# A change to a kernel

A Trainium2 kernel in raw Bass. Each change is traced through the code before it is run; then its result is given, and at the end why.

## The inputs

The reference program's inputs, by name, type and shape:

~~~text
x: float32 [16, 100, 1024]
ctx_4096: float32 [16, 361, 1024]
L0_xattn_Wq: float32 [1024, 4096]
L0_xattn_Wk: float32 [1024, 512]
L0_xattn_Wv: float32 [1024, 512]
L0_xattn_Wo: float32 [4096, 1024]
L0_ffn_c1_w: float32 [16, 1024]
L0_ffn_c2_w: float32 [3584, 16]
L0_ffn_w1: float32 [3584, 1024]
L0_ffn_w2t: float32 [3584, 1024]
~~~

## The kernel

This version passes the check below. Parts that the changes do not touch are left out, as marked.

~~~python
from contextlib import ExitStack
import concourse.bass as bass
from concourse import mybir
ALU = mybir.AluOpType
ACT = mybir.ActivationFunctionType
AX = mybir.AxisListType
F32 = mybir.dt.float32
F32R = mybir.dt.float32r
BF16 = mybir.dt.bfloat16
P = 128
EPS = 1e-5
PAIRS = ((0, 0), (0, 1), (1, 0))
def product(pe, out, left, right, chunks):
    for c in range(chunks):
        for a, b in PAIRS:
            last = pe.matmul(out, left(a, c), right(b, c),
                             start=(c == 0 and (a, b) == PAIRS[0]),
                             stop=(c == chunks - 1 and (a, b) == PAIRS[-1]))
    return last
def make_identity(nc, ident, ident_bf, made):
    with nc.Block() as block:
        @block.gpsimd
        def _(pool):
            pool.memset(ident[:, :], 0.0).then_inc(made, 1)
            pool.wait_ge(made, 1)
            pool.affine_select(out=ident[:, :], in_=ident[:, :], compare_op=ALU.not_equal, fill=1.0,
                               base=0, pattern=[[-1, P]], channel_multiplier=1).then_inc(made, 1)
            pool.wait_ge(made, 2)
            pool.tensor_copy(ident_bf[:, :], ident[:, :]).then_inc(made, 1)
def normalise(nc, sem, name, source, xt, ident):
    batches, rows, hidden = source.shape
    chunks = hidden // P
# ... lines 33 to 38 left out
    high, low = sem(name + "_high"), sem(name + "_low")
    waited = sem(name + "_waited")
    STEPS = 9
    with ExitStack() as mem:
        def sb(n, shape, dt=F32):
            return mem.enter_context(nc.sbuf_tensor(f"{name}_{n}", shape, dt))
# ... lines 45 to 48 left out
        turned_ps = [mem.enter_context(nc.psum_tensor(f"{name}_ps{i}", [P, chunks, P], F32)) for i in range(G)]
        block = mem.enter_context(nc.Block())
        def over_groups(eng, body):
            with eng.Fori(0, groups // 2 - 1) as i:
                for q in range(2):
                    body(2 * i + q, i, q, True)
            for q in range(2):
                body(groups - 2 + q, groups // 2 - 1, q, q == 0)
        def of_batch(b):
            return slice(b * rows, b * rows + rows) if isinstance(b, int) else bass.ds(b * rows, rows)
        @block.sync
        def _(sp):
            def load(b, q, t):
                sp.dma_start(raw[q][:rows, t, :],
                             source[bass.ds(b, 1)].rearrange("a r n -> (a r) n")).then_inc(landed[q][t], 16)
            for b in range(2 * G):
                load(b, b // G, b % G)
            with sp.Fori(0, groups // 2 - 1) as i:
                for q in range(2):
                    for t in range(G):
                        sp.wait_ge(turned, G * (2 * i + q) + t + 1)
                        sp.sem_inc(waited, 1)
                        load(G * (2 * i + q + 2) + t, q, t)
        @block.vector
        def _(dve):
            def statistics(g, k, q):
                for t in range(G):
                    dve.wait_ge(landed[q][t], 16 * (k + 1))
                    for c in range(2):
                        last = dve.bn_stats(stats[q][:rows, t, c, :], raw[q][:rows, t, c * half:(c + 1) * half])
                last.then_inc(step, 1)
                dve.wait_ge(step, STEPS * g + 1)
                dve.sem_inc(waited, 1)
                for t in range(G):
                    last = dve.bn_aggr(moments[q][:rows, t, :], stats[q][:rows, t, :, :])
                last.then_inc(step, 1)
            def inverse(g, q, s):
                v = [small[q][:rows, n, :] for n in range(7)]
                dve.wait_ge(rooted if s == 1 else step, g + 1 if s == 1 else STEPS * g + 2 + s)
                if s == 0:
                    dve.tensor_scalar(v[0], moments[q][:rows, :, 1], EPS, None, ALU.add).then_inc(step, 1)
# ... lines 90 to 95 left out
                elif s == 4:
                    dve.tensor_scalar(v[3], v[4], -0.5, 1.5, ALU.mult, ALU.add).then_inc(step, 1)
# ... lines 98 to 102 left out
            def low_part(g, t):
                b = G * g + t
                dve.wait_ge(high, b + 1)
                dve.tensor_tensor(xt[:, 1, :, of_batch(b)], turned_ps[t][:, :, :rows],
                                  xt[:, 0, :, of_batch(b)].bitcast(F32), ALU.subtract).then_inc(low, 1)
            def body(g, k, q, more):
                if more:
                    statistics(g + 1, k + q, 1 - q)
                    inverse(g + 1, 1 - q, 0)
                for t in range(G):
                    low_part(g, t)
                    if more:
                        inverse(g + 1, 1 - q, t + 1)
                if more:
                    inverse(g + 1, 1 - q, 5)
                    inverse(g + 1, 1 - q, 6)
# ... lines 119 to 121 left out
            over_groups(dve, body)
        @block.scalar
        def _(act):
# ... lines 125 to 127 left out
            def high_part(g, t):
                b = G * g + t
                act.wait_ge(turned, b + 1)
                act.activation(xt[:, 0, :, of_batch(b)], turned_ps[t][:, :, :rows], ACT.Copy).then_inc(high, 1)
            def body(g, k, q, more):
                act.wait_ge(step, STEPS * (g + 1))
                for t in range(G):
                    act.activation(raw[q][:rows, t, :], raw[q][:rows, t, :], ACT.Identity,
                                   scale=small[q][:rows, 5, t:t + 1],
                                   bias=small[q][:rows, 6, t:t + 1]).then_inc(ready, 1)
                high_part(g, 0)
                if more:
                    root(g + 1, 1 - q)
                for t in range(1, G):
                    high_part(g, t)
            root(0, 0)
            over_groups(act, body)
        @block.tensor
        def _(pe):
            def turn(g, q, t):
                pe.wait_ge(ready, G * g + t + 1)
                for c in range(chunks):
                    last = pe.transpose(turned_ps[t][:, c, :rows], raw[q][:rows, t, c * P:(c + 1) * P],
                                        ident[:rows, :rows])
                last.then_inc(turned, 1)
            for t in range(G):
                turn(0, 0, t)
            for t in range(G):
                pe.wait_ge(low, t + 1)
                turn(1, 1, t)
            with pe.Fori(0, groups // 2 - 1) as i:
                for q in range(2):
                    for t in range(G):
                        pe.wait_ge(low, G * (2 * i + q + 1) + t + 1)
                        turn(2 * i + q + 2, q, t)
def project_queries(nc, sem, wq, kv_sources, wkv, xt, q_dram, xt_dram, scale, batches, rows):
    hidden = wq.shape[0]
    chunks = hidden // P
    heads = q_dram.shape[2]
    tokens = batches * rows
    tiles, width = 4, tokens // 4
    landed = [sem(f"wq_landed{i}") for i in range(2)]
    high, low = sem("wq_high"), sem("wq_low")
    summed = sem("q_summed")
    out_act, out_dve = sem("q_out_act"), sem("q_out_dve")
    stage_free, saved = [sem(f"q_stage_free{i}") for i in range(2)], sem("xt_saved")
    with ExitStack() as mem:
        def sb(n, shape, dt=F32):
            return mem.enter_context(nc.sbuf_tensor(n, shape, dt))
        raw = [sb(f"wq_raw{i}", [P, chunks, P]) for i in range(2)]
        w = [sb(f"wq_parts{i}", [P, 2, chunks, P], F32R) for i in range(2)]
        stage = [sb(f"q_stage{i}", [P, tokens]) for i in range(2)]
        acc = mem.enter_context(nc.psum_tensor("q_acc", [P, 2, tiles, 512], F32))
        block = mem.enter_context(nc.Block())
# ... lines 182 to 189 stand in the diff
                at = slice(h * P, (h + 1) * P) if isinstance(h, int) else bass.ds(h * P, P)
                sp.dma_start(raw[p][:, :, :], wq_v[:, :, at]).then_inc(landed[p], 16)
            def store(h, p):
                sp.wait_ge(out_act, 2 * h + 2 + 4)
                sp.wait_ge(out_dve, 2 * h + 2 + 4)
                sp.dma_start(q_v[bass.ds(h, 1)].rearrange("a d b r -> (a d) b r"),
# ... lines 196 to 210 stand in the diff
                        "(c p) n -> p c n", p=P)[:, :, at:at + P]).then_inc(landed[n % 2], 16)
                if q == 0:
                    store(heads - 2, 0)
# ... lines 214 to 226 stand in the diff
                act.wait_ge(landed[p], 16 * (k + 1))
                act.activation(w[p][:, 0], raw[p][:, :, :], ACT.Copy).then_inc(high, 1)
            def evacuate(k, p):
                h = 2 * k + p
                act.wait_ge(stage_free[p], 16 * (k + 1))
                for t in (0, 2):
                    act.wait_ge(summed, tiles * h + t + 1)
                    act.activation(stage[p][:, t * width:(t + 1) * width], acc[:, p, t, :width], ACT.Copy,
                                   scale=scale).then_inc(out_act, 1)
            split(0, 0)
            split(0, 1)
            with act.Fori(0, heads // 2 - 1) as i:
                for p in range(2):
                    evacuate(i, p)
# ... lines 241 to 247 stand in the diff
                evacuate(heads // 2 - 1, q)
        @block.vector
        def _(dve):
            def split(k, p):
                dve.wait_ge(high, 2 * k + p + 1)
                dve.tensor_tensor(w[p][:, 1], raw[p][:, :, :], w[p][:, 0].bitcast(F32),
                                  ALU.subtract).then_inc(low, 1)
            def evacuate(k, p):
                h = 2 * k + p
                dve.wait_ge(stage_free[p], 16 * (k + 1))
                for t in (1, 3):
                    dve.wait_ge(summed, tiles * h + t + 1)
                    dve.tensor_scalar(stage[p][:, t * width:(t + 1) * width], acc[:, p, t, :width], scale, None,
                                      ALU.mult).then_inc(out_dve, 1)
            split(0, 0)
            split(0, 1)
            with dve.Fori(0, heads // 2 - 1) as i:
                for p in range(2):
# ... lines 266 to 272 stand in the diff
                                      wkv[:, weight, 0, :, at:at + P].bitcast(F32), ALU.subtract).then_inc(low, 1)
                evacuate(heads // 2 - 1, q)
        @block.tensor
        def _(pe):
            with pe.Fori(0, heads // 2) as i:
                for p in range(2):
                    h = 2 * i + p
                    pe.wait_ge(low, h + 1)
                    for t in range(tiles):
                        pe.wait_ge(out_act if t % 2 == 0 else out_dve, 2 * h + t // 2 + 1)
                        product(pe, acc[:, p, t, :width], lambda a, c: w[p][:, a, c, :],
                                lambda a, c: xt[:, a, c, t * width:(t + 1) * width], chunks).then_inc(summed, 1)
def attend(nc, sem, ctx, xt_dram, q_dram, wkv, o_dram, ident):
    batches, keys_ctx, hidden = ctx.shape
    _, d, heads, rows = q_dram.shape
    groups = wkv.shape[4] // d
    per = heads // groups
    chunks = hidden // P
    kv = keys_ctx + rows
    kvp = kv + kv % 2
    row_chunks = [(c * P, min(P, keys_ctx - c * P)) for c in range((keys_ctx + P - 1) // P)]
# ... lines 294 to 296 left out
    cols = per * rows
    half = cols // 2
    tile = 116
    tiles = [(t * tile, min(tile, cols - t * tile)) for t in range((cols + tile - 1) // tile)]
    NT = len(tiles)
    N = groups * NT
    SB, TB, OB, KB, RB, LAG = 2, 2, 2, 2, 4, 3
    FIRST = chunks + groups
    USES = NC + chunks + groups
    half_at = [max(t for t, (a, _) in enumerate(tiles) if a < half) + 1, NT]
# ... lines 307 to 311 left out
    products = chunks * len(PAIRS)
# ... lines 313 to 320 left out
    def ended(i, more):
        out = [x // products for x in v_work(i) if x % products == products - 1]
        if more:
            if 0 <= i - T_FIRST < chunks:
                out.append(NC + i - T_FIRST)
            g, pieces = k_work(i)
            if products - 1 in pieces:
                out.append(NC + chunks + g)
        return out
    assert NC * P <= 512 and tile * NC <= 512 and FIRST % KB == 0 and USES % KB == 0 and N % RB == 0
# ... lines 331 to 339 left out
    cleared, waited = sem("attend_cleared"), sem("attend_waited")
    with ExitStack() as mem:
        def sb(n, shape, dt=F32):
            return mem.enter_context(nc.sbuf_tensor(n, shape, dt))
# ... lines 344 to 347 left out
        q_raw = [sb(f"q_raw{i}", [P, cols]) for i in range(2)]
        q = [sb(f"q_parts{i}", [P, 2, cols], F32R) for i in range(2)]
        probs = sb("probs", [P, RB, NC * P])
        pt = sb("pt", [P, 2, NC, cols], F32R)
        o = [sb(f"o_stage{i}", [P, cols]) for i in range(2)]
# ... lines 353 to 356 left out
        turned = mem.enter_context(nc.psum_tensor("turned", [P, TB, 512], F32))
        outs = mem.enter_context(nc.psum_tensor("outs", [P, OB, 512], F32))
        kvb = mem.enter_context(nc.psum_tensor("kvb", [P, KB, 512], F32))
# ... lines 360 to 368 left out
        def part_of(u, part, dt):
            if u >= NC + chunks:
                return kt[:, part, u - NC - chunks, :].bitcast(dt)
            if u >= NC:
                return hst[:, part, u - NC, :keys_ctx].bitcast(dt)
            return v[:kv_chunks[u][1], part, u, :].bitcast(dt)
# ... lines 375 to 377 left out
        def _(sp):
            def load_ctx(b):
                rows_b = ctx[bass.ds(b, 1)].rearrange("a r n -> (a r) n")
# ... lines 381 to 383 left out
            def load_latents(b):
                for part in range(2):
                    sp.dma_start(hst[:, part, :, keys_ctx:kv].bitcast(F32),
                                 xt_dram[part, :, :, bass.ds(b * rows, rows)]).then_inc(lat_landed, 16)
            def load_q(b, g):
                sp.dma_start(q_raw[g % 2][:, :],
                             q_v[g, bass.ds(b, 1)].rearrange("a d n -> (a d) n")).then_inc(q_landed[g % 2], 16)
            def store_o(b, g):
                sp.wait_ge(o_out, 2 * (groups * b + g + 1) + OB)
                sp.dma_start(o_v[g, bass.ds(b, 1)].rearrange("a d h r -> (a d) h r"),
                             o[g % 2][:, :].rearrange("p (h r) -> p h r", h=per)).then_inc(o_free[g % 2], 16)
# ... lines 395 to 422 left out
        def _(pool):
            pool.memset(hst[:, :, :, kv:].bitcast(F32), 0.0).then_inc(cleared, 1)
            pool.memset(probs[:, :, :], 0.0).then_inc(cleared, 1)
            pool.sem_inc(kv_free, KB)
            pool.sem_inc(o_out, OB)
            pool.sem_inc(o_free[0], 16)
            pool.sem_inc(o_free[1], 16)
            def split_q(b, g, part, h):
                at = slice(h * half, (h + 1) * half)
                if part == 0 and h == 0:
                    pool.wait_ge(q_landed[g % 2], 16 * (groups // 2 * b + g // 2 + 1))
                    pool.sem_inc(waited, 1)
                if part == 0:
                    pool.tensor_scalar(q[g % 2][:, 0, at], q_raw[g % 2][:, at], 1.0, 1.0,
                                       ALU.mult, ALU.mult).then_inc(q_high, 1)
                else:
                    pool.wait_ge(q_high, 2 * (groups * b + g) + h + 1)
                    pool.tensor_tensor(q[g % 2][:, 1, at], q_raw[g % 2][:, at], q[g % 2][:, 0, at].bitcast(F32),
                                       ALU.subtract).then_inc(q_split, 1)
            def batch(b, more):
                for i in range(N):
                    g, t = divmod(i, NT)
                    n = tiles[t][1]
                    pool.wait_ge(inverted, N * b + i + 1)
                    pool.sem_inc(waited, 1)
# ... lines 448 to 455 left out
            for h in range(2):
                for part in range(2):
                    split_q(0, 0, part, h)
# ... lines 459 to 462 left out
        def _(pe):
            def take(b, u):
                pe.wait_ge(kv_free, FIRST + USES * b + u + 1)
            def turn_ctx(c):
                u = NC + c
                for r, (a, n) in enumerate(row_chunks):
                    last = pe.transpose(kvb[:, u % KB, a:a + n], ctx_raw[:n, r, c * P:(c + 1) * P], ident[:n, :n])
                last.then_inc(kv_full, 1)
            def sum_keys(b, g, pieces):
                u = NC + chunks + g
                for x in pieces:
                    c, (a, e) = x // len(PAIRS), PAIRS[x % len(PAIRS)]
# ... lines 475 to 480 left out
            def sum_values(b, pieces):
                for y in pieces:
                    k, x = divmod(y, products)
                    at, n = kv_chunks[k]
                    c, (a, e) = x // len(PAIRS), PAIRS[x % len(PAIRS)]
# ... lines 486 to 491 left out
            def score(b, i):
                g, t = divmod(i, NT)
                at, n = tiles[t]
# ... lines 495 to 500 left out
            def turn(b, i):
                n = tiles[i % NT][1]
# ... lines 503 to 505 left out
                for k in range(NC):
                    last = pe.transpose(turned[:, i % TB, k * tile:k * tile + n],
                                        probs[:n, i % RB, k * P:(k + 1) * P], ident[:n, :n])
                last.then_inc(pt_full, 1)
            def weigh(b, g, h, s):
                for x in portion(NC * len(PAIRS), PARTS, s):
                    k, (a, e) = x // len(PAIRS), PAIRS[x % len(PAIRS)]
# ... lines 513 to 516 left out
                    mm = pe.matmul(outs[:, h, :half], v[:n, a, k, g * P:(g + 1) * P],
                                   pt[:n, e, k, h * half:(h + 1) * half],
                                   start=(x == 0), stop=(x == NC * len(PAIRS) - 1))
# ... lines 520 to 522 left out
            def batch(b, more):
                for i in range(STEPS):
# ... lines 525 to 542 left out
                    if more:
                        g, pieces = k_work(i)
# ... lines 545 to 562 left out
        def _(act):
            def high_part(b, u):
                act.wait_ge(kv_full, FIRST + USES * b + u + 1)
                act.activation(part_of(u, 0, F32R), bank_of(u), ACT.Copy).then_inc(kv_high, 1)
            def batch(b, more):
                for i in range(STEPS + 1):
                    j = i - LAG
                    if 0 <= j < N:
                        at, n = tiles[j % NT]
                        act.wait_ge(pt_full, N * b + j + 1)
                        act.activation(pt[:, 0, :, at:at + n], turned_tile(j, n), ACT.Copy).then_inc(pt_high, 1)
# ... lines 574 to 590 left out
        def _(dve):
            def low_part(b, u):
                dve.wait_ge(kv_high, FIRST + USES * b + u + 1)
                dve.tensor_tensor(part_of(u, 1, F32R), bank_of(u), part_of(u, 0, F32),
                                  ALU.subtract).then_inc(kv_free, 1)
            def batch(b, more):
                for i in range(STEPS + 1):
# ... lines 598 to 613 left out
                    if 0 <= j < N:
                        at, n = tiles[j % NT]
                        dve.wait_ge(pt_high, N * b + j + 1)
                        dve.tensor_tensor(pt[:, 1, :, at:at + n], turned_tile(j, n),
                                          pt[:, 0, :, at:at + n].bitcast(F32), ALU.subtract).then_inc(pt_low, 1)
# ... lines 619 to 643 left out
def gate_weights(nc, sem, rank, inter, c1_raw, c2_raw, landed, x1t, c1t, c2s, zs, ident):
    hidden = c1_raw.shape[1]
    chunks, blocks = hidden // P, inter // P
    starts = GATE_STARTS
    K = starts[-1] + rank
    tokens = x1t.shape[3]
    width = tokens // 4
    per = 4
# ... lines 652 to 654 left out
    with ExitStack() as mem:
        banks = mem.enter_context(nc.psum_tensor("gate_banks", [P, 8, 512], F32))
# ... lines 657 to 661 left out
        def _(pe):
            pe.wait_ge(landed, 32 * len(starts))
            for h in range(2):
                for c in range(4):
                    last = pe.transpose(banks[:, h, c * P:(c + 1) * P],
                                        c1_raw[:, (4 * h + c) * P:(4 * h + c + 1) * P], ident[:, :])
                last.then_inc(full, 1)
            for r in range(rounds):
                if 2 + r >= 8:
                    pe.wait_ge(done, r - 5)
                for k in range(per):
                    last = pe.transpose(banks[:, (2 + r) % 8, k * P:(k + 1) * P], c2_raw[:, per * r + k, :], ident[:, :])
                last.then_inc(full, 1)
# ... lines 675 to 679 left out
        def _(act):
            for h in range(2):
                act.wait_ge(full, h + 1)
                act.activation(c1t[:, 0, 4 * h:4 * h + 4, :], banks[:, h, :].rearrange("p (c n) -> p c n", c=4),
                               ACT.Copy).then_inc(high, 1)
            for r in range(rounds):
                act.wait_ge(full, 3 + r)
                act.activation(c2s[:, r * 512:(r + 1) * 512], banks[:K, (2 + r) % 8, :], ACT.Copy).then_inc(high, 1)
            act.wait_ge(cleared, 1)
            for t in range(4):
                act.wait_ge(full, 3 + rounds + t)
                act.activation(zs[:, t * width:(t + 1) * width], banks[:K, 1 + t, :width], ACT.Copy).then_inc(high, 1)
        @block.vector
        def _(dve):
            for h in range(2):
                dve.wait_ge(high, h + 1)
                dve.tensor_tensor(c1t[:, 1, 4 * h:4 * h + 4, :], banks[:, h, :].rearrange("p (c n) -> p c n", c=4),
                                  c1t[:, 0, 4 * h:4 * h + 4, :].bitcast(F32), ALU.subtract).then_inc(done, 1)
            for r in range(rounds):
                low = slice(starts[1], starts[1] + rank)
                at = slice(r * 512, (r + 1) * 512)
                dve.wait_ge(high, 3 + r)
                dve.tensor_tensor(c2s[low, at], banks[low, (2 + r) % 8, :], c2s[low, at].bitcast(F32),
                                  ALU.subtract).then_inc(done, 1)
            for t in range(4):
                low = slice(starts[2], K)
                at = slice(t * width, (t + 1) * width)
                dve.wait_ge(high, 3 + rounds + t)
                dve.tensor_tensor(zs[low, at], banks[low, 1 + t, :width], zs[low, at].bitcast(F32),
                                  ALU.subtract).then_inc(done, 1)
def hidden_layer(nc, sem, w1, x1t, c2s, zs, h_dram, ident, ident_bf, sparsity):
    inter, hidden = w1.shape
    chunks, blocks = hidden // P, inter // P
    pairs = blocks // 2
    tokens = x1t.shape[3]
    tiles = 4
    width = tokens // tiles
    tt = zs.shape[1] // P
    tail = tokens - (tt - 1) * P
    per = 2 * P // sparsity
    picks = [(a, min(4, tt - a)) for a in range(0, tt, 4)]
    NP = len(picks)
    parts = ((0, 8), (8, tt - 8))
    landed, turned = [sem(f"w1_landed{i}") for i in range(2)], sem("w1_turned")
    high, low = sem("w1_high"), sem("w1_low")
    gated, compared, masked, step = sem("gated"), sem("compared"), sem("masked"), sem("mask_step")
    mask_turned, mask_out = sem("mask_turned"), sem("mask_out")
    summed, h_out, made = sem("h_summed"), sem("h_out"), sem("keys_made")
    stored = [sem(f"h_stored{i}") for i in range(2)]
    waited = sem("gate_waited")
    with ExitStack() as mem:
        def sb(n, shape, dt=F32):
            return mem.enter_context(nc.sbuf_tensor("hid_" + n, shape, dt))
        raw = [sb(f"raw{i}", [P, hidden]) for i in range(2)]
        w = [sb(f"w{i}", [P, 2, chunks, P], F32R) for i in range(2)]
        top = sb("top", [P, tt * per])
        lead = sb("lead", [P, tt * per])
        keys = sb("keys", [P, sparsity])
        key_bf = sb("key_bf", [P, sparsity], BF16)
        equal = sb("equal", [P, tt * per, sparsity], BF16)
        mask = [sb(f"mask{i}", [P, tt * per, sparsity], BF16) for i in range(2)]
        mask_t = sb("mask_t", [P, tokens], BF16)
        h = [sb(f"h{i}", [P, tokens]) for i in range(2)]
        gate = mem.enter_context(nc.psum_tensor("gate", [P, 2, 512], F32))
        turn = mem.enter_context(nc.psum_tensor("turn", [P, 2, 512], F32))
        acc = mem.enter_context(nc.psum_tensor("hid_acc", [P, tiles, 512], F32))
        block = mem.enter_context(nc.Block())
        w1_v = w1.rearrange("(j p) n -> j p n", p=P)
        def over_pairs(eng, body):
            with eng.Fori(0, pairs // 2 - 1) as k:
                body(2 * k, 0, True)
                body(2 * k + 1, 1, True)
            body(pairs - 2, 0, True)
            body(pairs - 1, 1, False)
        @block.sync
        def _(sp):
            def load(j, p):
                sp.dma_start(raw[p][:, :], w1_v[bass.ds(j, 1)].rearrange("a p n -> (a p) n")).then_inc(landed[p], 16)
            def store(j, p):
                sp.wait_ge(h_out, tiles * (j + 2))
                sp.dma_start(h_dram[bass.ds(j, 1)].rearrange("a p n -> (a p) n"), h[p][:, :]).then_inc(stored[p], 16)
            load(0, 0)
            load(1, 1)
            with sp.Fori(0, pairs - 1) as i:
                for p in range(2):
                    sp.wait_ge(turned, 2 * (2 * i + p + 1))
                    load(2 * i + p + 2, p)
                    store(2 * i + p, p)
            store(blocks - 2, 0)
            store(blocks - 1, 1)
            for p in range(2):
                sp.wait_ge(stored[p], 16 * (pairs + 1))
        @block.gpsimd
        def _(pool):
            pool.iota(keys[:, :], [[-1, sparsity]], base=sparsity, channel_multiplier=0,
# ... lines 775 to 777 left out
            pool.sem_inc(stored[0], 16)
            pool.sem_inc(stored[1], 16)
            pool.sem_inc(h_out, tiles)
            pool.sem_inc(summed, tiles)
            pool.sem_inc(mask_out, 2)
            pool.sem_inc(compared, 1)
        @block.tensor
        def _(pe):
            def turn_w(i, p, s):
                if s == 0:
                    pe.wait_ge(landed[p], 16 * (i + 1))
                for c in range(4):
                    last = pe.transpose(turn[:, s, c * P:(c + 1) * P], raw[p][:, (4 * s + c) * P:(4 * s + c + 1) * P],
                                        ident[:, :])
                last.then_inc(turned, 1)
            def gates(i, k):
                a, n = picks[k]
                pe.wait_ge(compared, NP * i + k + 1)
                pe.sem_inc(waited, 1)
                for x in range(n):
                    last = pe.matmul(gate[:, x // 2, (x % 2) * 2 * P:(x % 2 + 1) * 2 * P],
                                     zs[:, (a + x) * P:(a + x + 1) * P], c2s[:, bass.ds(i * 2 * P, 2 * P)],
                                     start=True, stop=True)
                last.then_inc(gated, 1)
            def turn_mask(i, m, p, s):
# ... lines 803 to 805 left out
                for k in range(n):
                    q = P if lo + k < tt - 1 else tail
                    at = (lo + k) * per + p * (per // 2)
                    last = pe.transpose(turn[:, s, :].bitcast(BF16)[:, k * P:k * P + q],
                                        mask[m][:q, at:at + per // 2, :].rearrange("q a b -> q (a b)"),
                                        ident_bf[:q, :q])
                last.then_inc(mask_turned, 1)
            def sums(j, p, t):
                pe.wait_ge(h_out, tiles * j + t + 1)
                product(pe, acc[:, t, :width], lambda a, c: w[p][:, a, c, :],
                        lambda a, c: x1t[:, a, c, t * width:(t + 1) * width], chunks).then_inc(summed, 1)
            def body(i, m, more):
                for p in range(2):
                    j = 2 * i + p
                    another = more or p == 0
                    pe.wait_ge(low, 2 * j + 2)
                    sums(j, p, 0)
                    if another:
                        pe.wait_ge(mask_out, 2 * j + 2)
                        turn_w(i + p, 1 - p, 0)
                    if more:
                        gates(i + 1, 2 * p)
                    sums(j, p, 1)
                    if another:
                        turn_w(i + p, 1 - p, 1)
                    sums(j, p, 2)
                    if another:
                        pe.wait_ge(low, 2 * j + 4)
                    turn_mask(i, m, p, 0)
                    turn_mask(i, m, p, 1)
                    if more:
                        gates(i + 1, 2 * p + 1)
                    sums(j, p, 3)
# ... lines 839 to 842 left out
            over_pairs(pe, body)
        @block.scalar
        def _(act):
            def high_part(j, p, s):
                act.wait_ge(turned, 2 * j + s + 1)
                act.activation(w[p][:, 0, 4 * s:4 * s + 4, :], turn[:, s, :].rearrange("q (c n) -> q c n", c=4),
                               ACT.Copy).then_inc(high, 1)
            def mask_part(j, s):
# ... lines 851 to 853 left out
                act.wait_ge(h_out, tiles * (j + 1))
                act.activation(mask_t[:, a:e], turn[:, s, :].bitcast(BF16)[:, :e - a], ACT.Copy).then_inc(mask_out, 1)
            def body(i, m, more):
                for p in range(2):
                    j = 2 * i + p
                    if more or p == 0:
                        act.wait_ge(summed, tiles * (j + 1))
                        high_part(j + 1, 1 - p, 0)
                        high_part(j + 1, 1 - p, 1)
                    mask_part(j, 0)
                    mask_part(j, 1)
            high_part(0, 0, 0)
            high_part(0, 0, 1)
            over_pairs(act, body)
        @block.vector
        def _(dve):
            def low_part(j, p, s):
                dve.wait_ge(high, 2 * j + s + 1)
                dve.tensor_tensor(w[p][:, 1, 4 * s:4 * s + 4, :], turn[:, s, :].rearrange("q (c n) -> q c n", c=4),
                                  w[p][:, 0, 4 * s:4 * s + 4, :].bitcast(F32), ALU.subtract).then_inc(low, 1)
            def spread(ap, g):
                return ap.rearrange("q (a c) -> q a c", c=1).to_broadcast([P, g, sparsity])
            def pick(i, m, k):
                a, n = picks[k]
                g = n * per
                at = slice(a * per, a * per + g)
# ... lines 880 to 894 left out
            def evacuate(i, p, t):
                j = 2 * i + p
                dve.wait_ge(summed, tiles * (j + 1) + t + 1)
                if t == 0:
                    dve.wait_ge(mask_out, 2 * j + 4)
                    dve.wait_ge(stored[p], 16 * (i + 1))
                at = slice(t * width, (t + 1) * width)
                dve.scalar_tensor_tensor(out=h[p][:, at], in0=acc[:, t, :width], scalar=0.0, in1=mask_t[:, at],
                                         op0=ALU.max, op1=ALU.mult).then_inc(h_out, 1)
            def body(i, m, more):
                for p in range(2):
                    j = 2 * i + p
                    if more or p == 0:
                        low_part(j + 1, 1 - p, 0)
                    if more:
                        pick(i + 1, 1 - m, 2 * p)
                    if more or p == 0:
                        low_part(j + 1, 1 - p, 1)
                    evacuate(i, p, 0)
                    evacuate(i, p, 1)
                    if more:
                        pick(i + 1, 1 - m, 2 * p + 1)
                    evacuate(i, p, 2)
                    evacuate(i, p, 3)
            dve.wait_ge(made, 2)
            low_part(0, 0, 0)
            low_part(0, 0, 1)
            for k in range(NP):
                pick(0, 0, k)
            over_pairs(dve, body)
def project_out(nc, sem, name, left, weights, residual, out, beside=None):
    chunks, _, tokens = left.shape
    cols = 512
    halves = weights.shape[1] // cols
    per = 4
    quads = chunks // per
    whole = tokens // P
    tail = tokens - whole * P
    tiles = whole + 1
    w_landed = [sem(f"{name}_w_landed{i}") for i in range(2)]
    l_landed = [sem(f"{name}_l_landed{i}") for i in range(2)]
    r_landed = [sem(f"{name}_r_landed{i}") for i in range(2)]
# ... lines 937 to 944 stand in the diff
        w_raw = [sb(f"w_raw{i}", [P, per, cols]) for i in range(2)]
        w = sb("w", [P, 2, chunks, cols], F32R)
        l_raw = [sb(f"l_raw{i}", [P, per, P]) for i in range(2)]
        l = [sb(f"l{i}", [P, 2, per, P], F32R) for i in range(2)]
        res = [sb(f"res{i}", [P, cols]) for i in range(2)]
        y = [sb(f"y{i}", [P, cols]) for i in range(2)]
        acc = [mem.enter_context(nc.psum_tensor(f"{name}_acc{i}", [P, cols], F32)) for i in range(2)]
# ... lines 952 to 1068 stand in the diff
    tokens = batches * rows
    d = P
    heads = wq.shape[1] // d
    groups = wk.shape[1] // d
    inter = w1.shape[0]
    rank = c1.shape[0]
    sparsity = 64
    padded = (tokens + P - 1) // P * P
    def scratch(name, shape, dt=F32):
        return nc.dram_tensor(name, shape, dt).ap()
    with ExitStack() as ctx_all:
        def sem(name):
            return ctx_all.enter_context(nc.semaphore(name))
        def sb(mem, name, shape, dt=F32):
            return mem.enter_context(nc.sbuf_tensor(name, shape, dt))
        q_dram = scratch("q_scratch", (batches, d, heads, rows))
        xt_dram = scratch("xt_scratch", (2, P, chunks, tokens))
        o_dram = scratch("o_scratch", (heads, d, tokens))
        x1_dram = scratch("x1_scratch", (batches, rows, hidden))
        h_dram = scratch("h_scratch", (inter // P, P, tokens))
        ident = sb(ctx_all, "ident", [P, P])
        ident_bf = sb(ctx_all, "ident_bf", [P, P], BF16)
        make_identity(nc, ident, ident_bf, sem("identity_made"))
        with ExitStack() as mem:
            wkv = sb(mem, "wkv", [P, 2, 2, chunks, wk.shape[1]], F32R)
            with ExitStack() as mem_x:
                xt = sb(mem_x, "xt", [P, 2, chunks, tokens], F32R)
                normalise(nc, sem, "ln1", x, xt, ident)
                project_queries(nc, sem, wq, (wk, wv), wkv, xt, q_dram, xt_dram, float(d) ** -0.5, batches, rows)
            attend(nc, sem, ctx, xt_dram, q_dram, wkv, o_dram, ident)
        with ExitStack() as mem:
# ... lines 1100 to 1102 left out
            project_out(nc, sem, "wo", o_dram, wo, x.rearrange("b r n -> (b r) n"),
                        x1_dram.rearrange("b r n -> (b r) n"),
                        beside=lambda pool: load_gate_weights(pool, c1, c2, c1_raw, c2_raw,
# ... lines 1106 to 1134 left out
~~~

## The check

Each version is built for the chip and then run in the instruction-level simulator with its race detector on. The run must end, and the outputs must be finite and agree with the reference within bounds. A version can fail by a data race, a semaphore race, a deadlock, NaN or inf, wrong values, a read of memory that it has not written, or a refusal by the build. The simulator fills memory that was never written with NaN and refuses most reads of bytes that still belong to an earlier tile.

## Change 1, to the kernel above

~~~diff
--- before.py
+++ after.py
@@ -182,8 +182,8 @@
         wq_v = wq.rearrange("(c p) n -> p c n", p=P)
         q_v = q_dram.rearrange("b d h r -> h d b r")
         pieces = [(weight, at) for weight in range(2) for at in range(0, wkv.shape[4], P)]
-        def after_head(n):
-            return range(n * len(pieces) // 2, (n + 1) * len(pieces) // 2)
+        def before_head(q):
+            return range(len(pieces)) if q == 0 else ()
         @block.sync
         def _(sp):
             def load(h, p):
@@ -196,15 +196,13 @@
                              stage[p][:, :].rearrange("p (b r) -> p b r", b=batches)).then_inc(stage_free[p], 16)
             load(0, 0)
             load(1, 1)
-            for part in range(2):
-                sp.dma_start(xt_dram[part], xt[:, part].bitcast(F32)).then_inc(saved, 16)
             with sp.Fori(0, heads // 2 - 1) as i:
                 for p in range(2):
                     sp.wait_ge(low, 2 * i + p + 1)
                     load(2 * i + p + 2, p)
                     store(2 * i + p, p)
             for q in range(2):
-                for n in after_head(q):
+                for n in before_head(q):
                     weight, at = pieces[n]
                     sp.wait_ge(low, heads + n - 1)
                     sp.dma_start(raw[n % 2][:, :, :], kv_sources[weight].rearrange(
@@ -214,13 +212,17 @@
             store(heads - 1, 1)
             for p in range(2):
                 sp.wait_ge(stage_free[p], 16 * (heads // 2 + 1))
-            sp.wait_ge(saved, 32)
+            sp.wait_ge(saved, 16 * 2 * chunks // 2)
         @block.gpsimd
         def _(pool):
             pool.sem_inc(stage_free[0], 16)
             pool.sem_inc(stage_free[1], 16)
             pool.sem_inc(out_act, 4)
             pool.sem_inc(out_dve, 4)
+            for n in range(chunks):
+                part, c = n % 2, n - n % 2
+                pool.wait_ge(summed, tiles * (2 * n + 1))
+                pool.dma_start(xt_dram[part, :, c:c + 2], xt[:, part, c:c + 2].bitcast(F32)).then_inc(saved, 16)
         @block.scalar
         def _(act):
             def split(k, p):
@@ -241,7 +243,7 @@
                     act.wait_ge(summed, tiles * (2 * i + p + 1))
                     split(i + 1, p)
             for q in range(2):
-                for n in after_head(q):
+                for n in before_head(q):
                     weight, at = pieces[n]
                     act.wait_ge(landed[n % 2], 16 * (heads // 2 + n // 2 + 1))
                     act.activation(wkv[:, weight, 0, :, at:at + P], raw[n % 2][:, :, :], ACT.Copy).then_inc(high, 1)
@@ -266,7 +268,7 @@
                     evacuate(i, p)
                     split(i + 1, p)
             for q in range(2):
-                for n in after_head(q):
+                for n in before_head(q):
                     weight, at = pieces[n]
                     dve.wait_ge(high, heads + n + 1)
                     dve.tensor_tensor(wkv[:, weight, 1, :, at:at + P], raw[n % 2][:, :, :],
@@ -937,8 +939,9 @@
     stored = [sem(f"{name}_stored{i}") for i in range(2)]
     w_high, w_low = sem(name + "_w_high"), sem(name + "_w_low")
     l_high, l_low = sem(name + "_l_high"), sem(name + "_l_low")
-    used, added, waited = sem(name + "_used"), sem(name + "_added"), sem(name + "_waited")
-    assert whole % 2 == 0
+    used, added = sem(name + "_used"), sem(name + "_added")
+    waited, waited_pool = sem(name + "_waited"), sem(name + "_waited_pool")
+    assert whole % 2 == 0 and halves * tiles % 2 == 0
     with ExitStack() as mem:
         def sb(n, shape, dt=F32):
             return mem.enter_context(nc.sbuf_tensor(f"{name}_{n}", shape, dt))
@@ -952,117 +955,142 @@
         block = mem.enter_context(nc.Block())
         left_v = left.rearrange("(q k) d t -> q d k t", k=per)
         w_v = weights.rearrange("(q k p) n -> q p k n", k=per, p=P)
-        def over_tiles(eng, h, body):
+        def over_half(eng, h, pair, body):
             base = h * tiles
-            body(0, base // 2, base % 2, P)
+            pair(base)
             with eng.Fori(0, (whole - 2) // 2) as i:
-                for s in (1, 2):
+                for s in (2, 3):
                     body(2 * i + s, i + (base + s) // 2, (base + s) % 2, P)
-            for last in (whole - 1, whole):
-                body(last, (base + last) // 2, (base + last) % 2, P if last < whole else tail)
+            body(whole, (base + whole) // 2, (base + whole) % 2, tail)
+        def at_tile(tt, h, rows):
+            return bass.ds(tt * P, rows), slice(h * cols, (h + 1) * cols)
         @block.sync
         def _(sp):
-            def rows_of(tt, h, rows):
-                return bass.ds(tt * P, rows), slice(h * cols, (h + 1) * cols)
-            def store(tt, h, i, p, rows):
-                sp.wait_ge(added, 2 * i + p + 1 + 2)
+            def load_left(tt, n, u, m, rows):
+                sp.wait_ge(l_low, n * quads + u + 1)
                 sp.sem_inc(waited, 1)
-                sp.dma_start(out[rows_of(tt, h, rows)], y[p][:rows, :]).then_inc(stored[p], 16)
+                sp.dma_start(l_raw[u % 2][:, :, :rows],
+                             left_v[m][:, :, bass.ds(tt * P, rows)]).then_inc(l_landed[u % 2], 16)
+            def load_residual(tt, h, i, p, rows):
+                sp.wait_ge(added, 2 * i + p + 1)
+                sp.sem_inc(waited, 1)
+                sp.dma_start(res[p][:rows, :], residual[at_tile(tt, h, rows)]).then_inc(r_landed[p], 16)
             for h in range(halves):
-                def tile_loads(tt, i, p, rows):
-                    n = 2 * i + p
-                    sp.dma_start(res[p][:rows, :], residual[rows_of(tt, h, rows)]).then_inc(r_landed[p], 16)
+                def pair(base):
                     for m in range(quads):
-                        if isinstance(tt, int) and tt == 0:
-                            sp.wait_ge(w_low, h * quads + m + 1)
-                            sp.dma_start(w_raw[(h * quads + m) % 2][:, :, :],
-                                         w_v[m, :, :, h * cols:(h + 1) * cols]).then_inc(w_landed[(h * quads + m) % 2], 16)
-                        sp.wait_ge(l_low, n * quads + m + 1)
-                        sp.sem_inc(waited, 1)
-                        sp.dma_start(l_raw[(p * quads + m) % 2][:, :, :rows],
-                                     left_v[m][:, :, bass.ds(tt * P, rows)]).then_inc(l_landed[(p * quads + m) % 2], 16)
-                        if m == 3 and not (isinstance(i, int) and n == 0):
-                            if isinstance(tt, int) and tt == 0:
-                                store(whole, h - 1, i + p - 1, 1 - p, tail)
-                            else:
-                                store(tt - 1, h, i + p - 1, 1 - p, P)
-                over_tiles(sp, h, tile_loads)
-            store(whole, halves - 1, (halves * tiles - 1) // 2, (halves * tiles - 1) % 2, tail)
-            for p in range(2):
-                sp.wait_ge(stored[p], 16 * (1 + halves * tiles // 2))
+                        g = h * quads + m
+                        load_left(0, base, 2 * m, m, P)
+                        sp.wait_ge(w_low, g + 1)
+                        sp.dma_start(w_raw[g % 2][:, :, :],
+                                     w_v[m, :, :, h * cols:(h + 1) * cols]).then_inc(w_landed[g % 2], 16)
+                        load_left(1, base, 2 * m + 1, m, P)
+                        if m == quads // 2:
+                            for t in range(2):
+                                load_residual(t, h, (base + t) // 2, (base + t) % 2, P)
+                def body(tt, i, p, rows):
+                    for m in range(quads):
+                        load_left(tt, 2 * i + p, m, m, rows)
+                        if m == quads // 2:
+                            load_residual(tt, h, i, p, rows)
+                over_half(sp, h, pair, body)
         @block.gpsimd
         def _(pool):
             pool.sem_inc(w_low, 2)
             pool.sem_inc(l_low, 2)
             pool.sem_inc(used, 2)
             pool.sem_inc(added, 2)
-            pool.sem_inc(stored[0], 16)
-            pool.sem_inc(stored[1], 16)
-            if beside:
-                beside(pool)
+            for h in range(halves):
+                def body(tt, i, p, rows):
+                    pool.wait_ge(added, 2 * i + p + 1 + 2)
+                    pool.sem_inc(waited_pool, 1)
+                    pool.dma_start(out[at_tile(tt, h, rows)], y[p][:rows, :]).then_inc(stored[p], 16)
+                def pair(base):
+                    for t in range(2):
+                        body(t, (base + t) // 2, (base + t) % 2, P)
+                    if h == 0 and beside:
+                        beside(pool)
+                over_half(pool, h, pair, body)
+            for p in range(2):
+                pool.wait_ge(stored[p], 16 * (halves * tiles // 2))
         @block.scalar
         def _(act):
+            def high_left(n, u, rows):
+                act.wait_ge(l_landed[u % 2], 16 * (n * (quads // 2) + u // 2 + 1))
+                act.wait_ge(used, n * quads + u + 1)
+                act.activation(l[u % 2][:, 0, :, :rows], l_raw[u % 2][:, :, :rows], ACT.Copy).then_inc(l_high, 1)
             for h in range(halves):
-                def high_parts(tt, i, p, rows):
-                    n = 2 * i + p
+                def pair(base):
                     for m in range(quads):
-                        j = p * quads + m
-                        if isinstance(tt, int) and tt == 0:
-                            g = h * quads + m
-                            act.wait_ge(w_landed[g % 2], 16 * (g // 2 + 1))
-                            if h:
-                                act.wait_ge(used, 2 + ((tiles - 1) * quads + m + 1) + (h - 1) * tiles * quads)
-                            act.activation(w[:, 0, m * per:(m + 1) * per], w_raw[g % 2][:, :, :],
+                        g = h * quads + m
+                        high_left(base, 2 * m, P)
+                        act.wait_ge(w_landed[g % 2], 16 * (g // 2 + 1))
+                        if h:
+                            act.wait_ge(used, 2 + (base - 1) * quads + m + 1)
+                        for k in range(0, per, 2):
+                            act.activation(w[:, 0, m * per + k:m * per + k + 2], w_raw[g % 2][:, k:k + 2, :],
                                            ACT.Copy).then_inc(w_high, 1)
-                        act.wait_ge(l_landed[j % 2], 16 * (i * quads + j // 2 + 1))
-                        act.wait_ge(used, n * quads + m + 1)
-                        act.activation(l[j % 2][:, 0, :, :rows], l_raw[j % 2][:, :, :rows],
-                                       ACT.Copy).then_inc(l_high, 1)
-                over_tiles(act, h, high_parts)
+                        high_left(base, 2 * m + 1, P)
+                def body(tt, i, p, rows):
+                    for m in range(quads):
+                        high_left(2 * i + p, m, rows)
+                over_half(act, h, pair, body)
         @block.vector
         def _(dve):
-            def add(i, p, rows):
-                dve.wait_ge(used, 2 + quads * (2 * i + p + 1))
+            def low_left(n, u, rows):
+                dve.wait_ge(l_high, n * quads + u + 1)
+                dve.tensor_tensor(l[u % 2][:, 1, :, :rows], l_raw[u % 2][:, :, :rows],
+                                  l[u % 2][:, 0, :, :rows].bitcast(F32), ALU.subtract).then_inc(l_low, 1)
+            def add(i, p, rows, units):
+                dve.wait_ge(used, 2 + units)
                 dve.wait_ge(r_landed[p], 16 * (i + 1))
-                dve.wait_ge(stored[p], 16 * (i + 1))
+                if not isinstance(i, int) or i > 0:
+                    dve.wait_ge(stored[p], 16 * i)
                 dve.tensor_tensor(y[p][:rows, :], acc[p][:rows, :], res[p][:rows, :], ALU.add).then_inc(added, 1)
             for h in range(halves):
-                def low_parts(tt, i, p, rows):
-                    n = 2 * i + p
+                def pair(base):
                     for m in range(quads):
-                        j = p * quads + m
-                        if isinstance(tt, int) and tt == 0:
-                            g = h * quads + m
-                            dve.wait_ge(w_high, g + 1)
-                            dve.tensor_tensor(w[:, 1, m * per:(m + 1) * per], w_raw[g % 2][:, :, :],
-                                              w[:, 0, m * per:(m + 1) * per].bitcast(F32),
-                                              ALU.subtract).then_inc(w_low, 1)
-                        dve.wait_ge(l_high, n * quads + m + 1)
-                        dve.tensor_tensor(l[j % 2][:, 1, :, :rows], l_raw[j % 2][:, :, :rows],
-                                          l[j % 2][:, 0, :, :rows].bitcast(F32), ALU.subtract).then_inc(l_low, 1)
-                        if m == 1 and not (isinstance(n, int) and n == 0):
-                            before = tail if isinstance(tt, int) and tt == 0 else P
-                            add(i + p - 1, 1 - p, before)
-                over_tiles(dve, h, low_parts)
-            add((halves * tiles - 1) // 2, (halves * tiles - 1) % 2, tail)
+                        g = h * quads + m
+                        low_left(base, 2 * m, P)
+                        if h and m == 0:
+                            add((base - 1) // 2, (base - 1) % 2, tail, base * quads)
+                        for k in range(0, per, 2):
+                            dve.wait_ge(w_high, 2 * g + k // 2 + 1)
+                            low = dve.tensor_tensor(w[:, 1, m * per + k:m * per + k + 2], w_raw[g % 2][:, k:k + 2, :],
+                                                    w[:, 0, m * per + k:m * per + k + 2].bitcast(F32), ALU.subtract)
+                        low.then_inc(w_low, 1)
+                        low_left(base, 2 * m + 1, P)
+                    add(base // 2, base % 2, P, base * quads + 2 * quads - 1)
+                def body(tt, i, p, rows):
+                    for m in range(quads):
+                        low_left(2 * i + p, m, rows)
+                        if m == 1:
+                            add(i + p - 1, 1 - p, P, (2 * i + p) * quads)
+                over_half(dve, h, pair, body)
+            n = halves * tiles - 1
+            add(n // 2, n % 2, tail, (n + 1) * quads)
         @block.tensor
         def _(pe):
+            def unit(n, u, m, p, rows):
+                pe.wait_ge(l_low, n * quads + u + 1 + 2)
+                for k in range(per):
+                    for a, c in PAIRS:
+                        last = pe.matmul(acc[p][:rows, :], l[u % 2][:, a, k, :rows], w[:, c, m * per + k, :],
+                                         start=(m == 0 and k == 0 and (a, c) == PAIRS[0]),
+                                         stop=(m == quads - 1 and k == per - 1 and (a, c) == PAIRS[-1]))
+                last.then_inc(used, 1)
             for h in range(halves):
-                def sums(tt, i, p, rows):
-                    n = 2 * i + p
-                    pe.wait_ge(added, n + 1)
+                def pair(base):
                     for m in range(quads):
-                        j = p * quads + m
-                        if isinstance(tt, int) and tt == 0:
-                            pe.wait_ge(w_low, h * quads + m + 1 + 2)
-                        pe.wait_ge(l_low, n * quads + m + 1 + 2)
-                        for k in range(per):
-                            for a, c in PAIRS:
-                                last = pe.matmul(acc[p][:rows, :], l[j % 2][:, a, k, :rows], w[:, c, m * per + k, :],
-                                                 start=(m == 0 and k == 0 and (a, c) == PAIRS[0]),
-                                                 stop=(m == quads - 1 and k == per - 1 and (a, c) == PAIRS[-1]))
-                        last.then_inc(used, 1)
-                over_tiles(pe, h, sums)
+                        pe.wait_ge(w_low, h * quads + m + 1 + 2)
+                        for t in range(2):
+                            if m == 0:
+                                pe.wait_ge(added, base + t + 1)
+                            unit(base, 2 * m + t, m, (base + t) % 2, P)
+                def body(tt, i, p, rows):
+                    pe.wait_ge(added, 2 * i + p + 1)
+                    for m in range(quads):
+                        unit(2 * i + p, m, m, p, rows)
+                over_half(pe, h, pair, body)
 def cross_attention_and_sparse_ffn(nc, x, ctx, wq, wk, wv, wo, c1, c2, w1, w2t, out):
     batches, rows, hidden = x.shape
     chunks = hidden // P
~~~

### Trace

1. The diff in order.
   - `after_head` becomes `before_head`: all `pieces` at q = 0, on sp, scalar and vector (`raw`, `wkv`, `landed`, `high`, `low`).
   - Two sp copies of `xt` to `xt_dram` become `chunks` copies on gpsimd gated by `summed`; the `saved` target changes.
   - `project_out` gains `waited_pool`, and its assert gains `halves * tiles % 2 == 0`.
   - `over_tiles` becomes `over_half`: tiles 0 and 1 share a weight pass (`pair`), then a loop, then the tail.
   - Stores move from sp to gpsimd; `stored` loses its initial 16; `beside` moves later; `res` loads get their own wait.
   - `w` is split in half-quads, with two `w_high` per quad.
   - The vector and PE orders change over `l`, `w`, `acc` and `y`.

2. Sizes. `gate_weights` transposes 2 × 4 chunks, so hidden = 1024, `chunks` = 8 and `halves` = 2. `gates(i + 1, 2 * p + 1)` calls for NP = 4, so tt is 13 to 16; `whole % 2 == 0` with a tail makes `tiles` odd. Below, `tiles` = 13 and `whole` = 12. The removed code stored at `m == 3`, so `quads` is at least 4 and `heads` at least 16.

3. Can the new xt copies wait for ever? The last is n = 7: `pool.wait_ge(summed, tiles * (2 * n + 1))` is 4 × 15 = 60. PE adds 4 per head, giving 64 for 16 heads, so it is reached. The slices are n = 0: part 0, c 0:2; n = 1: part 1, c 0:2; n = 7: part 1, c 6:8. All eight (part, pair) combinations are covered. Both sides are [128, 2, tokens] fp32, without a cast. `saved` ends at 128, and `16 * 2 * chunks // 2` is 128. sp holds the block until then, so `xt` is not freed early and `attend` reads landed data. Nothing in this block writes `xt`.

4. Do all pieces before `evacuate(heads // 2 - 1, 0)` stall anything? The load for n = 0 waits `low` >= heads − 1, the split of head heads−2, last user of `raw[0]`. n = 1 waits heads; n = 2 waits heads + 1, piece 0. Vector needs `high` heads + n + 1, and scalar needs `landed[n % 2]` at 16 × (heads/2 + n//2 + 1). None needs an evacuation. PE for the last two heads needs heads−4 and heads−3 evacuated, which happens in the last loop trip. `store(heads - 2, 0)` comes after the loads on sp, and both evacuators reach it. No cycle exists, and each `landed` has one DMA outstanding.

5. `over_half` indices. `pair` does tiles 0 and 1; the loop of 5 trips does 2 to 11; the body does 12. `2*i+p` equals base + tile: for base 13, s = 2, i = 7, p = 1 gives 15. 26 is even, so the assert holds.

6. The `l` ring. With U = n*quads + u and quads even, the slot is U % 2. sp waits `l_low` >= U + 1 over an initial 2, that is unit U−2 subtracted; scalar waits `used` >= U + 1, unit U−2 multiplied. `l_landed` asks 16 × (U//2 + 1), one DMA in flight per semaphore. In `pair` u = 2m + t for 0 to 7, and the next body starts at (base+2)*quads: continuous.

7. Weights over the half boundary. Is `w` overwritten too soon? Half 1, m = 0: `act.wait_ge(used, 2 + (base - 1) * quads + m + 1)` = 2 + 48 + 1, the tail tile's unit 0, the last old reader of that quad. Vector writes part 1 only after `w_high`, hence after that wait. The waits 2g+1 and 2g+2 match scalar's two increments per quad. `low.then_inc(w_low, 1)` sits on the second subtraction only; the Trainium skill calls the Vector queue strict FIFO, and describes a pipeline flush that keeps a next op from starting early, so its completion covers the first. `w_raw` reload g waits `w_low` >= g + 1, which means g−2 is finished.

8. PSUM. Two accumulations are now open together in `acc[0]` and `acc[1]`. Each is [128, 512] fp32, 2 KiB, so each has its own bank; the Trainium skill limits the `first_mm` clearing to one bank, so neither clears the other. Tile base's last unit is u = 2*quads − 2, and `add(base // 2, ..., base * quads + 2 * quads - 1)` waits for precisely it, while PE may still write the other bank. Tile 1 is added in body 2 at m == 1 with `used` >= 2 + 2*quads. PE refills a bank on `added` >= n + 1, which is tile n−2 added.

9. Does half 1 deadlock? PE's t = 1, m = 0 needs `added` >= 15, tile 12 added. Vector does that add after `low_left(base, 0, P)` and before any half 1 weight subtraction; it needs only the tail's units, its residual and `stored[0]` >= 96. Those units were loaded and split in the preceding body. sp's residual for tile 14 also needs 15, at m = 2, by which time the loads for m = 0 are issued. It closes.

10. Middle trip, n = 6: sp loads units 0 to 2, then its residual waits `added` >= 7, tile 4, added in body 5 at m == 1. Vector adds tile 5 in body 6. Tile 4's residual was issued in body 4. Each wait points to earlier work.

11. Stores. Pool waits `added` >= n + 3, tile n added. `y[p]` is reused after `stored[p]` >= 16*i, exactly i earlier stores of that parity. The first loop add has i = 0, so the wait is for 0, harmless on the first use of `y[1]`; `add(0, ...)` skips it. The last is n = 25 with 16 × 12. The final pool wait is 16 × 13 on each parity: 13 stores each. sp's removed final wait is replaced by it.

12. Are initial increments confusable? Vector cannot raise `l_low` before sp's first load, which itself needs pool's 2; the same holds for `w_low`, `used` (scalar before PE) and `added` (PE before vector). `waited_pool` keeps pool's marker apart from sp's.

13. `beside(pool)` now follows two stores, the second needing tile 1's add, which does not depend on `beside`. Its body is left out; its printed consumer, `pe.wait_ge(landed, 32 * len(starts))`, is in a later block. Operands stay legal: DMAs touch only SBUF and DRAM, and pool touches no PSUM.

14. Weighing. The riskiest access is scalar's overwrite of `w` at the half boundary while PE finishes the tail; the `used` wait of step 7 closes it. The interleaved banks close by step 8. No fault was found, so the forecast is that the version passes; the residue is the unseen `beside` and builder handling of pool DMAs with loop addresses.

Verdict before the run: it passes the check (chance of passing: 87 in 100).

### Result

The version failed with a data race.

~~~text
RaceCondition: Single-core race (core 0)
READ(w2_l_raw0) without proper synchronization with prior op WRITE(w2_l_raw0) that updates w2_l_landed0 to 128, but this READ only waited on w2_l_landed0 >= 112. The prior op is SDMA packets on HWDGE queue of SP (qSPDynamicHW) engines 0,1,2,3,4,5,6,7,8,9,10,11,12,13,14,15 (#625 on engine 0).
Prior Instruction I-9488 :  SP DMACopy out=[dt.float32@w2_l_raw0_set:[[512, 128], [128, 4], [1, 128]], R64[SP_bcreg0_lo:SP_bcreg0_hi]] in=[dt.float32@h_scratch_set:R[SP_tmp_9486][[1600, 128], [204800, 4], [1, 128]], R64[SP_bcreg0_lo:SP_bcreg0_hi]] queue=qSPDynamicHW mode=Copy oob_is_err=True cce_op=AluOpType.bypass single_packet=False ant_dge_precooked=True  update:S[w2_l_landed0]+=16
Current Instruction I-10113 : ACT Activation wait:S[w2_used]>=R[Activation_tmp_10110] out=[dt.float32r@w2_l0_set:[[1024, 128], [1, 512]]] in=[dt.float32@w2_l_raw0_set:[[512, 128], [1, 512]], 0, 1, 0] func=ActivationFunctionType.Copy  update:S[w2_l_high]++1
~~~

## Trying a fix

The ACT read of `w2_l_raw0` waited for `w2_l_landed0` >= 112, while the latest SP load raises it to 128. Step 6 took `quads` as even. In `high_left`, tile 2's unit 0 waits for 16 * (2 * (quads // 2) + 1), which is 112 for quads = 7; the first pair already put seven loads in slot 0, so the eighth is needed. The removed lines used `j = p * quads + m` and `i * quads + j // 2`, right for odd quads; the change replaced them. The slot slips too: tile 3's unit 0 takes `u % 2` = 0 straight after tile 2's unit 6 in slot 0, on SP, ACT, DVE and PE. The repair tried here counts units continuously per pair of tiles in every user of the ring; correcting the wait alone leaves the buffers colliding.

~~~diff
--- before.py
+++ after.py
@@ -980,9 +980,9 @@
                     for m in range(quads):
                         g = h * quads + m
-                        load_left(0, base, 2 * m, m, P)
+                        load_left(0, base - base % 2, base % 2 * quads + 2 * m, m, P)
                         sp.wait_ge(w_low, g + 1)
                         sp.dma_start(w_raw[g % 2][:, :, :],
                                      w_v[m, :, :, h * cols:(h + 1) * cols]).then_inc(w_landed[g % 2], 16)
-                        load_left(1, base, 2 * m + 1, m, P)
+                        load_left(1, base - base % 2, base % 2 * quads + 2 * m + 1, m, P)
                         if m == quads // 2:
                             for t in range(2):
@@ -990,5 +990,5 @@
                 def body(tt, i, p, rows):
                     for m in range(quads):
-                        load_left(tt, 2 * i + p, m, m, rows)
+                        load_left(tt, 2 * i, p * quads + m, m, rows)
                         if m == quads // 2:
                             load_residual(tt, h, i, p, rows)
@@ -1015,7 +1015,7 @@
         @block.scalar
         def _(act):
-            def high_left(n, u, rows):
-                act.wait_ge(l_landed[u % 2], 16 * (n * (quads // 2) + u // 2 + 1))
-                act.wait_ge(used, n * quads + u + 1)
+            def high_left(i, u, rows):
+                act.wait_ge(l_landed[u % 2], 16 * (i * quads + u // 2 + 1))
+                act.wait_ge(used, 2 * i * quads + u + 1)
                 act.activation(l[u % 2][:, 0, :, :rows], l_raw[u % 2][:, :, :rows], ACT.Copy).then_inc(l_high, 1)
             for h in range(halves):
@@ -1023,5 +1023,5 @@
                     for m in range(quads):
                         g = h * quads + m
-                        high_left(base, 2 * m, P)
+                        high_left(base // 2, base % 2 * quads + 2 * m, P)
                         act.wait_ge(w_landed[g % 2], 16 * (g // 2 + 1))
                         if h:
@@ -1030,8 +1030,8 @@
                             act.activation(w[:, 0, m * per + k:m * per + k + 2], w_raw[g % 2][:, k:k + 2, :],
                                            ACT.Copy).then_inc(w_high, 1)
-                        high_left(base, 2 * m + 1, P)
+                        high_left(base // 2, base % 2 * quads + 2 * m + 1, P)
                 def body(tt, i, p, rows):
                     for m in range(quads):
-                        high_left(2 * i + p, m, rows)
+                        high_left(i, p * quads + m, rows)
                 over_half(act, h, pair, body)
         @block.vector
@@ -1051,5 +1051,5 @@
                     for m in range(quads):
                         g = h * quads + m
-                        low_left(base, 2 * m, P)
+                        low_left(base - base % 2, base % 2 * quads + 2 * m, P)
                         if h and m == 0:
                             add((base - 1) // 2, (base - 1) % 2, tail, base * quads)
@@ -1059,9 +1059,9 @@
                                                     w[:, 0, m * per + k:m * per + k + 2].bitcast(F32), ALU.subtract)
                         low.then_inc(w_low, 1)
-                        low_left(base, 2 * m + 1, P)
+                        low_left(base - base % 2, base % 2 * quads + 2 * m + 1, P)
                     add(base // 2, base % 2, P, base * quads + 2 * quads - 1)
                 def body(tt, i, p, rows):
                     for m in range(quads):
-                        low_left(2 * i + p, m, rows)
+                        low_left(2 * i, p * quads + m, rows)
                         if m == 1:
                             add(i + p - 1, 1 - p, P, (2 * i + p) * quads)
@@ -1086,9 +1086,9 @@
                             if m == 0:
                                 pe.wait_ge(added, base + t + 1)
-                            unit(base, 2 * m + t, m, (base + t) % 2, P)
+                            unit(base - base % 2, base % 2 * quads + 2 * m + t, m, (base + t) % 2, P)
                 def body(tt, i, p, rows):
                     pe.wait_ge(added, 2 * i + p + 1)
                     for m in range(quads):
-                        unit(2 * i + p, m, m, p, rows)
+                        unit(2 * i, p * quads + m, m, p, rows)
                 over_half(pe, h, pair, body)
 def cross_attention_and_sparse_ffn(nc, x, ctx, wq, wk, wv, wo, c1, c2, w1, w2t, out):
~~~

Every ring user now counts U = 2 * i * quads + u with u carrying `p * quads`, so the slot is U's parity and `l_landed` asks for i * quads + u // 2 + 1 loads. Tile 2's unit 0 asks 128. The totals behind `l_low`, `l_high` and `used` stay the same, and no space is added. The remaining risk is a fault later in w2, past the point reached; its other counts hold for odd quads, so passing is likely. Chance of passing: 91 in 100.

The patched version passed the check.

The run confirms the diagnosis: the patch cures the fault, and no race shows further on. The slot repair and the wait repair ran only together, so neither is proven alone; the patched version was not run on a chip. It gives up nothing of the change: the shared weight pass and interleaved tiles remain. Seven for `quads` is read back from the message; it also follows from the printed `inter = w1.shape[0]` and the input list, since 3584 / 128 / 4 = 7.

## Why change 1 failed

A read that nothing else orders after the latest load into its buffer must wait, itself or through an engine that has waited, for the full count of that load; an earlier load's count says nothing of it. Before the change, a unit index carried over each pair of tiles chose both slot and count. The wait on `used` orders reuse of `l`, not the landing of a load.

A chip could be harmed too: the Trainium skill's DMA page says data has landed only at the full increment, so ScalarE could split stale bytes.

The trace in hindsight. Step 6 went wrong: "With U = n*quads + u and quads even, the slot is U % 2." No printed line makes `quads` even, and the new assert covers only `whole` and `halves * tiles`. The removed lines warned otherwise: their `p * quads` term carries slot parity from tile to tile, which matters only for odd `quads`. Running the new formula with an odd value exposes the short wait.

Step 2 gives only a lower bound for `quads`, and `chunks` comes from `left`, so the two projections can differ; the "0 to 7" in step 6, the 48 in step 7, and the m = 2 and "units 0 to 2" in steps 9 and 10 take `quads` as exactly 4. With seven, step 7 waits for 2 + 84 + 1 and the residual comes at m = 3.

Step 7 leaned partly on the Vector pipeline flush for completion. That flush is not a data-visibility fence, so it does not prove that the second subtraction's increment covers the first. The conclusion was not shown false: the queue is in order, and the patched version passed with the single `low.then_inc(w_low, 1)` as it was.

To carry over. When a change replaces a running ring index by a per-tile one, run the slot and semaphore formulas with a trip count that the ring's depth does not divide, here an odd one, unless a printed line forbids it, and ask what the removed parity term was for.
